# A change to a kernel

A Trainium2 kernel in raw Bass. Each change is traced through the code before it is run; then its result is given, and at the end why.

## The inputs

From the reference program:

~~~python
kernel_name = 'mk_prb_d1_jaxref_r4_622d3a'
~~~

The reference program's inputs, by name, type and shape:

~~~text
L0_attn_x: float32 [4, 2048, 512]
L0_attn_Wq: float32 [512, 512]
L0_attn_Wk: float32 [512, 128]
L0_attn_Wv: float32 [512, 128]
L0_attn_Wo: float32 [512, 512]
L0_ffn_gate_w: float32 [32, 512]
L0_ffn_w_gate_up: float32 [32, 512, 704]
L0_ffn_w_down: float32 [32, 352, 512]
L0_ffn_ws_gate_up: float32 [512, 1408]
L0_ffn_ws_down: float32 [704, 512]
~~~

## The kernel

This version passes the check below. Parts that the changes do not touch are left out, as marked.

~~~python
from contextlib import ExitStack
import concourse.bass as bass
from concourse import mybir
ALU = mybir.AluOpType
ACT = mybir.ActivationFunctionType
AX = mybir.AxisListType
F32 = mybir.dt.float32
F32R = mybir.dt.float32r
BF16 = mybir.dt.bfloat16
U32 = mybir.dt.uint32
ds = bass.ds
P = 128
B, S, D = 4, 2048, 512
T = B * S
NH, NKV, HD = 16, 4, 32
GROUP = NH // NKV
KC = D // P
CH = 512
NT = CH // P
NC = T // CH
JC = S // CH
SCALE = HD ** -0.5
EPS = 1e-5
E, TOPK, NG, TG, CAP, I = 32, 6, 8, 3, 96, 352
# ... lines 25 to 32 left out
NKT = S // P
BG = B * NKV
NEG = -1.0e30
LOWEST = -3.0e38
C_Q, C_K, C_V, C_GU = 0, D, D + P, D + 2 * P
WCOL = C_GU + 2 * ISH
R3 = 3 * HD
R = 3
MROW = GROUP * NKT
# ... lines 42 to 44 left out
def carried(nc, ctx):
    def sb(name, shape, dt=F32):
        return ctx.enter_context(nc.sbuf_tensor(name, shape, dt))
    def sem(name):
        return ctx.enter_context(nc.semaphore(name))
    w_hi, w_lo = sb("w_hi", [P, KC * WCOL], F32R), sb("w_lo", [P, KC * WCOL], F32R)
# ... lines 51 to 55 left out
    return {"w_hi": w_hi[:].rearrange("p (k w) -> p k w", k=KC), "w_lo": w_lo[:].rearrange("p (k w) -> p k w", k=KC),
            "x_hi": x_hi[:], "x_lo": x_lo[:], "y_sb": y_sb[:], "ident": sb("ident", [P, P])[:],
            "x_sb": rows[:, 0:NT * D].rearrange("p (t d) -> p t d", d=D),
            "xn": rows[:, NT * D:2 * NT * D].rearrange("p (t d) -> p t d", d=D),
            "v_f": four[:, 0, :], "v_t": four[:, 1, :].rearrange("p (t d) -> p t d", d=P), "sil": four[:, 2, :],
            "h_sb": four[:, 3, :],
            "qst": [w[:, 0:GROUP * S].rearrange("p (h s) -> p h s", s=S) for w in (w_hi, w_lo)],
            "kst": [x[:].rearrange("p k s -> p (k s)") for x in (x_hi, x_lo)],
            "wgu0": rows[:, 0:WEXP].rearrange("p (k n) -> p k n", k=KC),
            "wdn0": rows[:, WEXP:WEXP + WDN].rearrange("p (k n) -> p k n", n=D),
            "xb": [four[0:CAP, q, :] for q in range(NQ)], "ids": sb("ids", [CAP, E, 2], U32)[:],
            "psum2": [[spare[:, g, q] for q in range(2)] for g in range(2)],
            "num": [four[:, q, :] for q in range(2)], "den": [four[:, 2 + q, :] for q in range(2)],
            "rden": [y_sb[:, q, :] for q in range(2)], "out": [y_sb[:, 2 + q, :] for q in range(2)],
            "qk_in": [[sem(f"qk_in{p}{c}") for c in range(JC)] for p in range(2)],
            "w_in": [sem(f"wgu_in{q}") for q in range(NQ)], "x_in": [sem(f"xb_in{q}") for q in range(NQ)],
            "wo_hi": w_hi[:, 0:KC * D].rearrange("p (k d) -> p k d", k=KC),
            "wo_lo": w_hi[:, KC * D:2 * KC * D].rearrange("p (k d) -> p k d", k=KC),
            "a_hi0": w_hi[:, 2 * KC * D:3 * KC * D].rearrange("p (k d) -> p k d", k=KC),
# ... lines 75 to 80 left out
def load_qk(sp, t, att, i, p, c):
    b = i // 2
    g = 2 * (i % 2) + p
    cols = slice(c * CH, (c + 1) * CH)
    qst, kst, qk_in = att["qst"][p], att["kst"][p], att["qk_in"]
    if isinstance(i, int):
        qh, ql = t["q_hi"][b, g], t["q_lo"][b, g]
        kh, kl = (t[n][b, 0, g * HD:(g + 1) * HD, :] for n in ("k_hi", "k_lo"))
    else:
        qh, ql = (t[n][ds(b, 1), ds(g, 1)].rearrange("o u p s -> (o u p) s") for n in ("q_hi", "q_lo"))
        kh, kl = (t[n][ds(b, 1), :, ds(g * HD, HD), :].rearrange("o u p s -> (o u p) s") for n in ("k_hi", "k_lo"))
    for r, src in enumerate((qh, qh, ql)):
        sp.dma_start(qst[r * HD:(r + 1) * HD, :, cols].bitcast(F32),
                     src[:, cols].rearrange("(h d) s -> d h s", d=HD)).then_inc(qk_in[p][c], 16)
    for r, src in enumerate((kh, kl, kh)):
        sp.dma_start(kst[r * HD:(r + 1) * HD, cols].bitcast(F32), src[:, cols]).then_inc(qk_in[p][c], 16)
def load_weights(sp, t, e, wgu, wdn, w_in):
    sp.dma_start(wgu, t["e_gu"][e].rearrange("(k p) n -> p k n", p=P)).then_inc(w_in, 16)
# ... lines 99 to 109 left out
def stage_a(nc, t, car):
    ctx = ExitStack()
    with ctx:
        def sb(name, shape, dt=F32):
            return ctx.enter_context(nc.sbuf_tensor(name, shape, dt))
        def ps(name, shape):
            return ctx.enter_context(nc.psum_tensor(name, shape, F32))
        def sem(name):
            return ctx.enter_context(nc.semaphore(name))
        w_hi, w_lo, x_hi, x_lo, x_sb, xn, y_sb, ident, v_f, v_t, sil, h_sb = (
# ... lines 120 to 125 left out
        before = sb("before", [P, P], BF16)
# ... lines 127 to 164 left out
        slot = sb("slot", [P, NT, TOPK], U32)
# ... lines 166 to 180 left out
        init_v = sem("init_v")
# ... lines 182 to 193 left out
        y_done = sem("y_done")
# ... lines 195 to 224 left out
        pieces = []
# ... lines 226 to 258 left out
        def _(sp):
            sp.dma_start(ident[:], t["ident"]).then_inc(cst_in, 16)
# ... lines 261 to 264 left out
            sp.wait_ge(init_v, 7)
# ... lines 266 to 275 left out
            def body(c, nxt, nxt2):
                sp.wait_ge(ysb_done, c * NT + 2)
                sp.sem_inc(sp_pass, 1)
# ... lines 279 to 284 left out
                sp.sem_inc(sp_pass, 1)
                sp.wait_ge(qhi_done, c * (NKV + 1) + NKV + 1)
                sp.sem_inc(sp_pass, 1)
# ... lines 288 to 292 left out
                sp.sem_inc(sp_pass, 1)
# ... lines 294 to 422 left out
        def _(dve):
# ... lines 424 to 493 left out
            def body(c, nxt, begin=False):
# ... lines 495 to 540 left out
                dve.sem_inc(dve_pass, 1)
# ... lines 542 to 612 left out
                for i in range(NT):
                    if nxt and i == 2:
                        xlo(c + 1, (2, 3))
                    dve.wait_ge(y_done, c * NT + i + 1)
# ... lines 617 to 624 left out
        def _(pe):
            M = nc.tensor.matmul
# ... lines 627 to 663 left out
            def body(c, nxt):
                pe.wait_ge(xlo_done, c * KC + KC)
                for i, col in enumerate([C_GU, C_V] + [C_Q + g * P for g in range(NKV)] + [C_K]):
# ... lines 667 to 673 left out
                    if i == 1:
                        pe.wait_ge(l_done, c + 1)
                        pe.wait_ge(pos_read, 2 * c)
                        pe.sem_inc(pe_pass, 1)
# ... lines 678 to 706 left out
                for i in range(NT):
# ... lines 708 to 721 left out
                    last.then_inc(y_done, 1)
            pe.wait_ge(cst_in, 48)
            transposes(0)
            pe.wait_ge(init_v, 7)
# ... lines 726 to 728 left out
def maxima_pieces():
    pieces = []
    for qt in range(NKT):
        for h in range(GROUP):
            n = (qt + 1) * P
            for j in range((n + CH - 1) // CH):
                k0, w = j * CH, min(CH, n - j * CH)
                if w == P and j:
                    k0, w = k0 - P, 2 * P
# ... lines 738 to 743 stand in the diff
    def sem(name):
        return ctx.enter_context(nc.semaphore(name))
# ... lines 746 to 755 stand in the diff
    g = 2 * (i % 2) + p
    v = t["v"].rearrange("(b k p) (g d) -> b g p k d", p=P, k=NKT, d=HD)
    v = v[b, g] if isinstance(i, int) else v[ds(b, 1), ds(g, 1)].rearrange("o u p k d -> (o u p) k d")
    sp.dma_start(att["vst"][p][:], v).then_inc(att["v_in"][p], 16)
def stage_m(nc, t, car, att):
    ctx = ExitStack()
    with ctx:
        def sb(name, shape, dt=F32):
            return ctx.enter_context(nc.sbuf_tensor(name, shape, dt))
        def ps(name, shape):
            return ctx.enter_context(nc.psum_tensor(name, shape, F32))
        def sem(name):
            return ctx.enter_context(nc.semaphore(name))
        def two(name, shape, dt=F32):
            return [sb(f"{name}{p}", shape, dt) for p in range(2)]
# ... lines 771 to 778 left out
        xb, ids, ident, y_out, w_in, x_in = (car[n] for n in ("xb", "ids", "ident", "y_out", "w_in", "x_in"))
        qst, kst, mx, neg, negt, bias, ysb = (att[n] for n in ("qst", "kst", "mx", "neg", "negt", "bias", "ysb"))
        gps, ups, yps, xtps, htps = (ps(n, [P, 512]) for n in ("gps", "ups", "yps", "xtps", "htps"))
        mps = ps("mps_m", [P, R, CH])
        cst_in = sem("cst_m")
        init_v = sem("init_m")
# ... lines 785 to 789 left out
        hid_done = sem("hid_done")
        ht_done = sem("ht_psum")
# ... lines 792 to 808 stand in the diff
            sp.dma_start(bias[:, CH - P:CH], t["cmask"]).then_inc(cst_in, 16)
            for n in range(1, NQ):
                load_weights(sp, t, n, wgu[n], wdn[n], w_in[n])
            load_v(sp, t, att, 0, 0)
            for n in range(NQ, E):
                sp.wait_ge(dn_done, n - NQ + 1)
                load_weights(sp, t, n, wgu[n % NQ], wdn[n % NQ], w_in[n % NQ])
                if n % NQ == 0 and n > 3 * NQ:
                    load_qk(sp, t, att, 0, 1, n // NQ - 4)
        @block.gpsimd
        def _(pool):
# ... lines 820 to 823 left out
            def scatter(n):
                pool.wait_ge(y_done, n + 1)
# ... lines 826 to 829 left out
            for n in range(1, E - 1):
# ... lines 831 to 834 left out
                else:
                    pool.wait_ge(y_done, 1)
                    scatter_rows(nc, t, car, ysb, 0)
        @block.scalar
        def _(act):
            def rows(n):
                act.wait_ge(xt_done, n + 1)
                nc.scalar.activation(xbt[n % 2][:].rearrange("p k s -> p (k s)"), xtps[:, 0:KC * CAP],
                                     ACT.Copy).then_inc(xt_read, 1)
            def hidden(n):
                act.wait_ge(ht_done, n + 1)
                nc.scalar.activation(hidt[n % 2][:, 0:IC - 1, :].rearrange("p k s -> p (k s)"),
# ... lines 847 to 866 stand in the diff
        @block.vector
# ... lines 868 to 878 stand in the diff
                dve.wait_ge(m_done, n + 1)
                if d is None:
                    V.tensor_reduce(mx[:, h * NKT + qt, j:j + 1], mps[:, n % R, 0:wr], AX.X,
                                    ALU.max).then_inc(mred_done, 1)
                else:
# ... lines 884 to 889 stand in the diff
                    dve.wait_ge(y_out, 16 * (n - NQ + 1))
                V.tensor_scalar(ysb[n % NQ][:], yps[0:CAP, :], ids[:, n, 1:2].bitcast(F32), None,
                                ALU.mult).then_inc(y_done, 1)
            for e in range(E):
                todo = quota(e)
                for n in todo[:LEAD]:
                    reduce(n)
                dve.wait_ge(sil_done, e + 1)
                dve.wait_ge(u_done, e + 1)
# ... lines 899 to 907 stand in the diff
        @block.tensor
        def _(pe):
            M, TR = nc.tensor.matmul, nc.tensor.transpose
            def piece(n):
                h, qt, j, k0, w, wr, d = pieces[n]
                if h == 0 and j == 0 and qt % NT == 0:
                    pe.wait_ge(qk_in[0][qt // NT], 96)
                if n >= R:
                    pe.wait_ge(mred_done, n + 1)
                M(mps[:, n % R, 0:w], qst[0][0:R3, h, qt * P:(qt + 1) * P], kst[0][0:R3, k0:k0 + w],
                  start=True, stop=True).then_inc(m_done, 1)
            def rows(n):
                q = n % NQ
                pe.wait_ge(x_in[q], 16 * (n // NQ) + 16)
                for k in range(KC):
                    last = TR(xtps[:, k * CAP:(k + 1) * CAP], xb[q][:, k * P:(k + 1) * P], ident[0:CAP, 0:CAP])
# ... lines 924 to 942 left out
            def down(n, k):
                q = n % NQ
                if k == 0:
                    pe.wait_ge(ht_read, n + 1)
                    if n:
                        pe.wait_ge(y_done, n)
# ... lines 949 to 953 left out
            for e in range(E):
                todo = quota(e)
# ... lines 956 to 960 left out
                for n in todo[1:2]:
                    piece(n)
                up(e)
                for n in todo[2:3]:
                    piece(n)
                if e < E - 1:
# ... lines 967 to 975 stand in the diff
                    for n in todo[4 + k:5 + k]:
                        piece(n)
                assert len(todo) <= 4 + IC
# ... lines 979 to 981 left out
def stage_b(nc, t, car, att):
    ctx = ExitStack()
    with ctx:
        def sb(name, shape, dt=F32):
            return ctx.enter_context(nc.sbuf_tensor(name, shape, dt))
        def ps(name, shape):
            return ctx.enter_context(nc.psum_tensor(name, shape, F32))
        def sem(name):
            return ctx.enter_context(nc.semaphore(name))
        def two(name, shape, dt=F32):
# ... lines 992 to 998 stand in the diff
        wo = sb("wo", [P, KC, D])
# ... lines 1000 to 1013 stand in the diff
        rsm_done = sem("rsm_done")
        rec_out = sem("rec_out")
        rden_in = sem("rden_in")
        s_done = sem("s_done")
        exp_done = sem("exp_done")
        sel_done = sem("sel_done")
        pv_done = sem("pv_done")
# ... lines 1021 to 1042 stand in the diff
        lasts = [n for n, (j, kt, r) in enumerate(steps) if r == 3]
        def fourth(f, pr):
# ... lines 1045 to 1062 stand in the diff
            def store(i, p, j):
                b = i // 2
                g = 2 * (i % 2) + p
                a = t["att"]
                a = a[b, g] if isinstance(i, int) else a[ds(b, 1), ds(g, 1)].rearrange("o u p s -> (o u p) s")
                bg = 2 * i + p
                sp.wait_ge(att_done, bg * JC + j + 3)
                sp.dma_start(a[:, j * CH:(j + 1) * CH], out[j % 2][:]).then_inc(att_out, 16)
                sp.wait_ge(att_out, 16 * (bg * JC + j + 2))
            def denominators(n):
                q = n % JC % 2
                sp.wait_ge(den_done, n + 2)
                for h in range(GROUP):
                    sp.dma_start(t["den"][q, h:h + 1], den[q][HD * h:HD * h + 1, :]).then_inc(den_out, 16)
                sp.wait_ge(den_out, 16 * GROUP * (n + 1))
                sp.dma_start(dsm[q][:], t["den"][q].rearrange("h (c e) -> (h c) e", e=EL)).then_inc(dsm_in, 16)
            def reciprocals(n):
# ... lines 1080 to 1083 left out
                for h in range(GROUP):
                    sp.dma_start(rden[q][HD * h:HD * (h + 1), :],
                                 t["rec"][q, h:h + 1].to_broadcast([HD, CH])).then_inc(rden_in, 16)
# ... lines 1087 to 1100 left out
            sp.sem_inc(att_out, 16)
            load_v(sp, t, att, 0, 1)
            for i in range(BG // 2 - 1):
                for p in range(2):
                    blocks(i, p)
                    for c in range(JC):
                        sp.wait_ge(s_done, (2 * i + p) * NU + GROUP * (lasts[-2] + 1 + NT * (c + 1)))
                        load_qk(sp, t, att, i + 1, p, c)
                    sp.wait_ge(pv_done, (2 * i + p) * NK + NK + 8)
# ... lines 1110 to 1112 left out
            sp.wait_ge(s_done, (BG - 1) * NU)
# ... lines 1114 to 1117 left out
        def _(pool):
            def normalize(bg, j):
                pool.wait_ge(rden_in, 16 * GROUP * (bg * JC + j + 1))
                pool.wait_ge(att_out, 16 * (bg * JC + j))
                nc.gpsimd.tensor_tensor(out[j % 2][:], num[j % 2][:], rden[j % 2][:], ALU.mult).then_inc(att_done, 1)
            def group(bg, prev):
                for k in range(NK):
                    if not prev and k == 8:
                        pool.wait_ge(att["ey_done"], E)
                        pool.wait_ge(car["y_out"], 16 * (E - 1))
                        scatter_rows(nc, t, car, att["ysb"], E - 1)
                    if steps[k][2] >= 0:
                        q0 = steps[k][2] * P
                        for pr in range(2):
                            pool.wait_ge(exp_done, bg * NU + GROUP * k + 2 * pr + 2 + R)
# ... lines 1133 to 1137 left out
                    if prev and k == SCALED - 1:
                        normalize(bg - 1, JC - 1)
                    for gi, f in enumerate(fours):
                        G = bg * NF + gi
                        for pr in range(2):
                            acc4 = psum2[gi % 2][pr][:]
                            if k == f + 2:
                                pool.wait_ge(exp_done, bg * NU + GROUP * (f + 1) + 2 * pr + 2 + R)
# ... lines 1146 to 1152 stand in the diff
                                nc.gpsimd.tensor_tensor(acc4, acc4, prb[:, (2 * n + pr) % RP],
                                                        ALU.add).then_inc(add_done, 1)
            pool.sem_inc(att_done, 2)
            pool.wait_ge(att["ey_done"], E - 1)
            pool.wait_ge(car["y_out"], 16 * (E - 2))
            scatter_rows(nc, t, car, att["ysb"], E - 2)
            group(0, False)
            for bg in range(1, BG):
                group(bg, True)
            pool.wait_ge(car["y_out"], 16 * E)
        @block.scalar
        def _(act):
# ... lines 1165 to 1176 stand in the diff
                nc.scalar.activation(num[j % 2][:], ops[:], ACT.Copy).then_inc(num_done, 1)
            def take_denominators(bg, j):
                nc.scalar.activation(den[j % 2][:], dps[:], ACT.Copy).then_inc(den_done, 1)
# ... lines 1180 to 1187 stand in the diff
                    if prev and k == LAG:
                        ended = [(bg - 1, JC - 1)]
                    for chunk in ended:
                        take_outputs(*chunk)
                    if not nxt and C0 <= k < C0 + 2 * KC:
                        n = (k - C0) % KC
                        if k < C0 + KC:
                            act.wait_ge(car["wo_in"], 16)
                            act.wait_ge(s_done, (BG - 1) * NU)
                            nc.scalar.activation(car["wo_hi"][:, n, :], wo[:, n, :], ACT.Copy).then_inc(car["w_hi_c"], 1)
                        else:
                            act.wait_ge(car["a_ld0"], 16)
                            nc.scalar.activation(car["a_hi0"][:, n, :], car["a_in0"][:, n, :].bitcast(F32),
                                                 ACT.Copy).then_inc(car["hi_first"], 1)
                    act.wait_ge(pv_done, bg * NK + k + 1)
# ... lines 1203 to 1210 stand in the diff
                                             bank(bg, GROUP * k + h)[:, q0:CH], ACT.Exp, scale=SCALE).then_inc(exp_done, 1)
                        for chunk in ended:
                            if h == 1:
                                take_denominators(*chunk)
                if not nxt:
                    take_outputs(bg, JC - 1)
                    take_denominators(bg, JC - 1)
            group(0, 0, True, prev=False)
            for bg in range(1, BG - 1):
                group(bg, bg % 2, True)
            group(BG - 1, 1, False)
        @block.vector
# ... lines 1223 to 1240 stand in the diff
            def group(bg, p, nxt, prev=True):
                for k in range(NK):
                    if not nxt and C0 <= k < C0 + 2 * KC:
                        n = (k - C0) % KC
                        if k < C0 + KC:
                            dve.wait_ge(car["w_hi_c"], n + 1)
                            V.tensor_tensor(car["wo_lo"][:, n, :], wo[:, n, :], car["wo_hi"][:, n, :].bitcast(F32),
                                            ALU.subtract).then_inc(car["w_lo_c"], 1)
                        else:
# ... lines 1250 to 1260 stand in the diff
                        invert(bg - 1, JC - 1)
            group(0, 0, True, prev=False)
            for bg in range(1, BG - 1):
                group(bg, bg % 2, True)
            group(BG - 1, 1, False)
# ... lines 1266 to 1289 stand in the diff
            def scores(bg, p, k, h):
# ... lines 1291 to 1303 stand in the diff
                j, kt, r = steps[k]
                q0 = max(r, 0) * P
                pe.wait_ge(exp_done, bg * NU + GROUP * (k + 1) + R)
                if r >= 0:
# ... lines 1308 to 1324 stand in the diff
                                 stop=(r == 3), skip_group_check=True)
# ... lines 1326 to 1336 stand in the diff
                                 start=opens, stop=False, skip_group_check=True)
# ... lines 1338 to 1348 stand in the diff
                        if prev and k + NK == f + DUE:
                            sum_of_four(bg - 1, gi)
                    if k >= LAG:
# ... lines 1352 to 1361 stand in the diff
                            if k == f + DUE:
                                sum_of_four(bg, gi)
# ... lines 1364 to 1370 stand in the diff
                ready(bg, bg % 2)
                group(bg, bg % 2, True)
            ready(BG - 1, 1)
            group(BG - 1, 1, False)
def stage_c(nc, t, car):
    ctx = ExitStack()
    with ctx:
        def sb(name, shape, dt=F32):
            return ctx.enter_context(nc.sbuf_tensor(name, shape, dt))
        def sem(name):
            return ctx.enter_context(nc.semaphore(name))
        def two(name, shape, dt=F32):
            return [sb(f"{name}{p}", shape, dt) for p in range(2)]
# ... lines 1384 to 1389 left out
        LAST = BG * JC - 1
# ... lines 1391 to 1393 left out
        w_lo = car["w_lo_c"]
# ... lines 1395 to 1399 left out
        y_done = sem("yc_done")
# ... lines 1401 to 1416 left out
        def _(sp):
            def body(i, nxt):
                for q in range(NQ):
                    c = NQ * i + q
                    if not nxt and q == NQ - 3:
                        sp.wait_ge(att_done, LAST + 3)
                        sp.dma_start(t["att"][B - 1, NKV - 1, :, (JC - 1) * CH:S], out[LAST % 2]).then_inc(att_out, 16)
                        sp.wait_ge(att_out, 16 * (LAST + 2))
                    if nxt or q < NQ - 2:
                        sp.wait_ge(lo_done, c + 1)
                        sp.sem_inc(sp_pass, 1)
                        load_att(sp, c + 2, q % 2)
                    if nxt or q < NQ - 3:
                        sp.wait_ge(y_st[(q + 3) % NQ], 16 * i + 16)
                        sp.sem_inc(sp_pass, 1)
                        load_base(sp, c + 3, (q + 3) % NQ)
            sp.sem_inc(y_st[NQ - 1], 16)
# ... lines 1434 to 1440 left out
        def _(pool):
            pool.wait_ge(rden_done, NT)
            nc.gpsimd.tensor_tensor(out[LAST % 2], num[LAST % 2], rden[LAST % 2], ALU.mult).then_inc(att_done, 1)
        @block.scalar
        def _(act):
            def high(i, q):
# ... lines 1447 to 1449 left out
                nc.scalar.activation(a_hi[p], a_in[p], ACT.Copy).then_inc(hi_done, 1)
            def store(c, q):
                act.wait_ge(y_done, NT * (c + 1))
                act.dma_start(rows(t["out"], c), y[q][:]).then_inc(y_st[q], 16)
            act.sem_inc(hi_done, 1)
# ... lines 1455 to 1467 left out
        def _(dve):
            V = nc.vector
            dve.sem_inc(lo_done, 1)
# ... lines 1471 to 1473 left out
            def body(i, nxt):
                for q in range(NQ):
# ... lines 1476 to 1479 left out
                    for n in range(NT):
                        dve.wait_ge(o_done, NT * (c + 2) + n + 1)
                        V.tensor_tensor(y[q][:, n, :], ops[:, NT * (q % 2) + n, :], y[q][:, n, :],
                                        ALU.add).then_inc(y_done, 1)
            body(0, True)
            dve.wait_ge(den_done, LAST + 2)
            for part in range(NT):
                cols = slice(part * P, (part + 1) * P)
                V.reciprocal(rden[LAST % 2][:, cols], den[LAST % 2][:, cols]).then_inc(rden_done, 1)
# ... lines 1489 to 1492 left out
        def _(pe):
            pe.sem_inc(o_done, 2 * NT)
            pe.wait_ge(w_lo, KC)
# ... lines 1496 to 1508 left out
def host_constants(np):
    tri = np.tril(np.ones((NG, NG), np.float32), -1).reshape(-1)
    row = np.concatenate([np.arange(E), np.arange(E) * CAP, tri]).astype(np.float32)
# ... lines 1512 to 1516 left out
def host_layout(np, a):
    gu = a["L0_ffn_ws_gate_up"]
    cols = []
# ... lines 1520 to 1536 left out
def kernel(**inputs):
# ... lines 1538 to 1547 left out
    with ExitStack() as ctx:
        car = carried(nc, ctx)
        stage_a(nc, t, car)
        with ExitStack() as inner:
            att = carried_to_b(nc, inner, car)
# ... lines 1553 to 1557 left out
~~~

## The check

Each version is built for the chip and then run in the instruction-level simulator with its race detector on. The run must end, and the outputs must be finite and agree with the reference within bounds. A version can fail by a data race, a semaphore race, a deadlock, NaN or inf, wrong values, a read of memory that it has not written, or a refusal by the build. The simulator fills memory that was never written with NaN and refuses most reads of bytes that still belong to an earlier tile. The race detector takes semaphore waits and drains, with what follows from them, as order. Queue order serves between TensorE's matmuls and transposes, except in the row-tile case below; on another engine it does not order a compute instruction's write after an earlier compute instruction's read, whatever the distance. It also counts as data races, when nothing orders them, two engines on one PSUM bank and 32-partition quadrant, reads included; two matmuls from different row tiles of one tiling mode into one bank and quadrant; and two Pool instructions in which different Q7 cores both read or both write the same 16 partitions, the cores being counted from each operand's start partition. A wait on an engine's compute instruction covers its earlier compute instructions. Most reads of SBUF or PSUM bytes last written under another tensor's name are refused, padding included.

## Change 1, to the kernel above

~~~diff
--- before.py
+++ after.py
@@ -738,6 +738,42 @@
                 d = n - P - k0
                 pieces.append((h, qt, j, k0, max(w, 2 * P), w, d if n - k0 == w else None))
     return pieces
+def attention_steps():
+    steps = [(j, kt, kt - JC * j) for j in range(JC) for kt in range(JC * (j + 1))]
+    return [(j, kt, r if r >= 0 else -1) for j, kt, r in steps]
+AHEAD = 20
+def maxima_by_step():
+    steps, pieces = attention_steps(), maxima_pieces()
+    order = [(k + len(steps) - AHEAD) % len(steps) for k in range(len(steps))]
+    room = [0.75 if steps[k][2] >= 2 else 1.0 for k in order]
+    cost = [64 + piece[5] for piece in pieces]
+    first = []
+    for x in range(len(steps)):
+        share = sum(room[:x]) / sum(room) * sum(cost)
+        first.append(sum(1 for n in range(len(pieces)) if sum(cost[:n + 1]) <= share + 1))
+    return first + [len(pieces)]
+def block_ends():
+    return [max(n for n, piece in enumerate(maxima_pieces()) if piece[1] // NT == c) for c in range(JC)]
+def negate_block(dve, att, mred, c):
+    n = c % JC
+    V = dve
+    neg, negt, mx = att["neg"], att["negt"], att["mx"]
+    dve.wait_ge(att["mred_done"], mred)
+    V.tensor_reduce(neg[:, c % 2, 0:GROUP * NT].rearrange("p (h q) -> p h q", q=NT),
+                    mx[:].rearrange("p (h q) j -> p h q j", q=NKT)[:, :, n * NT:(n + 1) * NT, :], AX.X,
+                    ALU.max, negate=True).then_inc(att["neg_done"], 1)
+    dve.wait_ge(att["neg_done"], c + 1)
+    if c >= 2:
+        dve.wait_ge(att["c_in"], 16 * NT * (c - 1))
+    V.transpose(negt[:, c % 2, :], neg[:, c % 2, :]).then_inc(att["turned"], 1)
+def maxima_row(act, att, p, c):
+    n = c % JC
+    act.wait_ge(att["turned"], c + 1)
+    act.wait_ge(att["c_in"], 16 * NT * c)
+    for x in range(NT):
+        row = att["qst"][p][R3:R3 + 1, :, n * CH:(n + 1) * CH].rearrange("o h (q x r) -> (o h) q x r", x=NT, r=HD)
+        act.dma_start(row[:, :, x, :].bitcast(F32),
+                      att["negt"][HD * x:HD * x + GROUP * NT, c % 2, :].bitcast(F32)).then_inc(att["c_in"], 16)
 def carried_to_b(nc, ctx, car):
     def sb(name, shape, dt=F32):
         return ctx.enter_context(nc.sbuf_tensor(name, shape, dt))
@@ -746,10 +782,10 @@
     def two(name, shape, dt=F32):
         return [sb(f"{name}{p}", shape, dt) for p in range(2)]
     return {"qst": car["qst"], "kst": car["kst"],
-            "vst": two("vst", [P, NKT, HD]), "mx": sb("mx", [P, MROW, JC]), "neg": sb("neg", [P, MROW]),
-            "negt": sb("negt", [MROW, P], F32R), "bias": sb("bias", [P, CH]),
+            "vst": two("vst", [P, NKT, HD]), "mx": sb("mx", [P, MROW, JC]), "neg": sb("neg", [P, 2, HD], F32R),
+            "negt": sb("negt", [P, 2, HD], F32R), "bias": sb("bias", [P, CH]),
             "ysb": [sb(f"ysb{q}", [CAP, D]) for q in range(NQ)], "qk_in": car["qk_in"],
-            "v_in": [sem("v_in0"), sem("v_in1")], "c_in": sem("c_in"), "c_done": sem("c_done"),
+            "v_in": [sem("v_in0"), sem("v_in1")], "c_in": sem("c_in"), "neg_done": sem("neg_done"), "turned": sem("turned"),
             "m_done": sem("m_done"), "mred_done": sem("mred_done"), "ey_done": sem("ey_done")}
 def load_v(sp, t, att, i, p):
     b = i // 2
@@ -792,17 +828,16 @@
         ht_read = sem("ht_done")
         dn_done = sem("dn_done")
         dve_pass = sem("dve_pass_m")
-        qk_in, c_in, c_done, m_done, mred_done, y_done = (
-            att[n] for n in ("qk_in", "c_in", "c_done", "m_done", "mred_done", "ey_done"))
+        qk_in, m_done, mred_done, y_done = (att[n] for n in ("qk_in", "m_done", "mred_done", "ey_done"))
         pieces = maxima_pieces()
-        NM = len(pieces)
-        LAST = E - 3
+        NM = maxima_by_step()[AHEAD]
+        ends = [n for n in block_ends() if n < NM]
+        LAST = E - 2
         def upto(e):
             return NM * e // (LAST + 1)
         def quota(e):
             return list(range(upto(e), upto(e + 1))) if e <= LAST else []
         LEAD = 2
-        TAIL = E - 2
         block = ctx.enter_context(nc.Block())
         @block.sync
         def _(sp):
@@ -847,20 +882,15 @@
                                      htps[:, 0:(IC - 1) * CAP], ACT.Copy)
                 nc.scalar.activation(hidt[n % 2][0:IT, IC - 1, :], htps[0:IT, (IC - 1) * CAP:IC * CAP],
                                      ACT.Copy).then_inc(ht_read, 1)
-            act.sem_inc(c_done, 1)
-            act.sem_inc(c_in, 16)
             rows(0)
             for n in range(E):
                 if n:
                     hidden(n - 1)
                 act.wait_ge(g_done, n + 1)
                 nc.scalar.activation(sil[n % 2][:], gps[0:CAP, 0:I], ACT.Silu).then_inc(sil_done, 1)
-                if n == TAIL:
-                    act.wait_ge(m_done, NM + 1)
-                    act.wait_ge(c_in, 16)
-                    nc.scalar.activation(negt[:], mps[0:MROW, NM % R, 0:P], ACT.Copy).then_inc(c_done, 1)
-                    act.wait_ge(c_done, 2)
-                    act.dma_start(qst[0][R3:R3 + 1, :, :].bitcast(F32), negt[:].bitcast(F32)).then_inc(c_in, 16)
+                for c, end in enumerate(ends):
+                    if n and end in quota(n - 1):
+                        maxima_row(act, att, 0, c)
                 if n < E - 1:
                     rows(n + 1)
             hidden(E - 1)
@@ -868,11 +898,12 @@
         def _(dve):
             V = nc.vector
             V.memset(mx[:], LOWEST).then_inc(init_v, 1)
+            V.memset(neg[:].bitcast(F32), 0.0).then_inc(init_v, 1)
             V.memset(bias[:, 0:CH - P], 0.0).then_inc(init_v, 1)
             for p in range(2):
                 V.memset(kst[p][R3:R3 + 1, :].bitcast(F32), 1.0).then_inc(init_v, 1)
             dve.wait_ge(cst_in, 16)
-            dve.wait_ge(init_v, 4)
+            dve.wait_ge(init_v, 5)
             dve.sem_inc(mred_done, R)
             def reduce(n):
                 h, qt, j, k0, w, wr, d = pieces[n]
@@ -884,6 +915,8 @@
                     dve.sem_inc(dve_pass, 1)
                     V.tensor_tensor_reduce(mps[:, n % R, 0:wr], mps[:, n % R, 0:wr], bias[:, CH - wr:CH], 1.0, LOWEST,
                                            ALU.add, ALU.max, mx[:, h * NKT + qt, j:j + 1]).then_inc(mred_done, 1)
+                if n in ends:
+                    negate_block(V, att, n + 1 + R, ends.index(n))
             def weighted(n):
                 dve.wait_ge(dn_done, n + 1)
                 if n >= NQ:
@@ -899,9 +932,6 @@
                 V.tensor_tensor(hid[e % 2][:], sil[e % 2][:], ups[0:CAP, 0:I], ALU.mult).then_inc(hid_done, 1)
                 for n in todo[LEAD:]:
                     reduce(n)
-                if e == LAST:
-                    dve.wait_ge(mred_done, NM + R)
-                    V.tensor_reduce(neg[:], mx[:], AX.X, ALU.max, negate=True).then_inc(mred_done, 1)
                 if e:
                     weighted(e - 1)
             weighted(E - 1)
@@ -967,9 +997,6 @@
                     rows(e + 1)
                 for n in todo[3:4]:
                     piece(n)
-                if e == TAIL:
-                    pe.wait_ge(mred_done, NM + 1 + R)
-                    TR(mps[0:MROW, NM % R, 0:P], neg[:], ident[:]).then_inc(m_done, 1)
                 for k in range(IC):
                     if e:
                         down(e - 1, k)
@@ -992,7 +1019,7 @@
             return [sb(f"{name}{p}", shape, dt) for p in range(2)]
         LAG = 2
         RP = 16
-        qst, kst, vst, mx, neg, negt, bias = (att[n] for n in ("qst", "kst", "vst", "mx", "neg", "negt", "bias"))
+        qst, kst, vst, mx, bias = (att[n] for n in ("qst", "kst", "vst", "mx", "bias"))
         psum2, num, den, rden, out, ident = (car[n] for n in ("psum2", "num", "den", "rden", "out", "ident"))
         prb = sb("prb", [P, RP, 2, CH])
         ones = sb("ones_b", [P, HD])
@@ -1000,14 +1027,14 @@
         EL = GROUP * CH // P
         dsm = two("dsm", [P, EL])
         rsm = two("rsm", [P, EL])
-        C0 = 16
+        C0 = 24
         sps = ps("sps", [P, R, CH])
         mps = ps("mps", [P, R, CH])
         ops = ps("ops", [P, CH])
         dps = ps("dps", [P, CH])
         init_v = sem("init_b")
-        qk_in, v_in, c_in, c_done, m_done, mred_done = (
-            att[n] for n in ("qk_in", "v_in", "c_in", "c_done", "m_done", "mred_done"))
+        qk_in, v_in, c_in, m_done, mred_done = (
+            att[n] for n in ("qk_in", "v_in", "c_in", "m_done", "mred_done"))
         att_out, att_done, den_done = (car[n] for n in ("att_out", "att_done", "den_done"))
         den_out = sem("den_out")
         dsm_in = sem("dsm_in")
@@ -1021,22 +1048,24 @@
         add_done = sem("add_done")
         ones_done = sem("ones_done")
         num_done = sem("num_done")
-        steps = [(j, kt, kt - JC * j) for j in range(JC) for kt in range(JC * (j + 1))]
+        steps = attention_steps()
         NK = len(steps)
         NU = GROUP * NK
-        steps = [(j, kt, r if r >= 0 else -1) for j, kt, r in steps]
         fours = [n for n, (j, kt, r) in enumerate(steps) if r < 0 and kt % 4 == 0]
         NF = len(fours)
         ADDS = 6
         END = BG - 1
+        OPEN = GROUP * (NK - AHEAD + 1)
+        def direct(bg, gi):
+            return bg == END and fours[gi] >= NK - AHEAD + 4
         def added(bg, gi, n):
-            if bg == END:
-                return ADDS * END * NF + (ADDS - 2) * gi + n
-            return ADDS * (bg * NF + gi) + n
+            fewer = sum(2 for g in range(gi) if direct(bg, g))
+            return ADDS * (bg * NF + gi) - fewer + n
         def bank(bg, u):
-            if bg == END and u % (2 * R) >= R:
-                return mps[:, u % (2 * R) - R, :]
-            return sps[:, u % (2 * R if bg == END else R), :]
+            if bg == END and u >= OPEN:
+                w = (u - OPEN) % (2 * R)
+                return mps[:, w, :] if w < R else sps[:, (OPEN + w) % R, :]
+            return sps[:, u % R, :]
         DUE = 9
         INVERTED, SCALED = LAG + 5, LAG + 8
         diag = [n for n, (j, kt, r) in enumerate(steps) if r >= 0]
@@ -1045,18 +1074,14 @@
             return f + 4 + (pr if f + 4 in diag else 0)
         pieces = maxima_pieces()
         NM = len(pieces)
-        MI = NM + 1
-        M1 = 37
-        work = [1.0 * (CH - max(r, 0) * P) + (1.1 if steps[k - LAG][2] < 0 else 1.6) *
-                (CH - max(steps[k - LAG][2], 0) * P) + CH for k, (j, kt, r) in enumerate(steps)][:M1]
-        cost = [64 + piece[5] for piece in pieces]
-        def upto(k):
-            share = sum(work[:k]) / sum(work) * sum(cost)
-            return sum(1 for n in range(NM) if sum(cost[:n + 1]) <= share + 1)
-        first = [upto(k) for k in range(M1)] + [NM] * (NK - M1 + 1)
-        def quota(k):
-            return range(first[k], first[k + 1])
-        MFIN = M1
+        ends = block_ends()
+        first = maxima_by_step()
+        def maxima(bg, k):
+            if k >= NK - AHEAD:
+                x = k - (NK - AHEAD)
+                return [(bg + 1, n) for n in range(first[x], first[x + 1])] if bg < END else []
+            x = k + AHEAD
+            return [(bg, n) for n in range(first[x], first[x + 1])]
         block = ctx.enter_context(nc.Block())
         @block.sync
         def _(sp):
@@ -1146,7 +1171,7 @@
                                 pool.wait_ge(ones_done, 2 * G + pr + 1)
                                 nc.gpsimd.tensor_tensor(acc4, prb[:, (2 * f + pr) % RP],
                                                         prb[:, (2 * (f + 1) + pr) % RP], ALU.add).then_inc(add_done, 1)
-                            elif k == f + 3 or (k == fourth(f, pr) and bg < END):
+                            elif k == f + 3 or (k == fourth(f, pr) and not direct(bg, gi)):
                                 n = f + 2 if k == f + 3 else f + 3
                                 pool.wait_ge(exp_done, bg * NU + GROUP * n + 2 * pr + 2 + R)
                                 pool.wait_ge(add_done, added(bg, gi, 2 * (n - f - 2) + pr + 1))
@@ -1165,12 +1190,6 @@
             act.sem_inc(exp_done, R)
             act.sem_inc(num_done, 1)
             act.sem_inc(den_done, 1)
-            def maxima(bg, p):
-                act.wait_ge(m_done, bg * MI + MI)
-                act.wait_ge(c_in, 16 * bg + 16)
-                nc.scalar.activation(negt[:], mps[0:GROUP * NKT, NM % R, 0:P], ACT.Copy).then_inc(c_done, 1)
-                act.wait_ge(c_done, bg + 2)
-                act.dma_start(qst[p][R3:R3 + 1, :, :].bitcast(F32), negt[:].bitcast(F32)).then_inc(c_in, 16)
             def take_outputs(bg, j):
                 act.wait_ge(pv_done, bg * NK + lasts[j] + 1 + 8)
                 act.wait_ge(att_done, bg * JC + j + 1)
@@ -1180,8 +1199,10 @@
             def group(bg, p, nxt, prev=True):
                 for k, (j, kt, r) in enumerate(steps):
                     q0 = max(r, 0) * P
-                    if nxt and k == MFIN + 2:
-                        maxima(bg + 1, 1 - p)
+                    for back in (2,):
+                        for g, n in maxima(bg, k - back) if k >= back else maxima(bg - 1, NK + k - back) if bg else []:
+                            if n in ends:
+                                maxima_row(act, att, g % 2, JC * g + ends.index(n))
                     ended = []
                     if k - LAG - 1 in lasts:
                         ended = [(bg, lasts.index(k - LAG - 1))]
@@ -1203,8 +1224,9 @@
                     kk = k - RP // 2
                     gi = [n for n, f in enumerate(fours) if f <= kk % NK < f + 4]
                     if gi and (kk >= 0 or prev):
-                        taken = (2, 2, 4, 6 if bg < END or kk < 0 else 4)[kk % NK - fours[gi[0]]]
-                        act.wait_ge(add_done, added(bg - 1 if kk < 0 else bg, gi[0], taken))
+                        of = bg - 1 if kk < 0 else bg
+                        taken = (2, 2, 4, 4 if direct(of, gi[0]) else 6)[kk % NK - fours[gi[0]]]
+                        act.wait_ge(add_done, added(of, gi[0], taken))
                     for h in range(GROUP):
                         act.wait_ge(s_done, bg * NU + GROUP * k + h + 1)
                         nc.scalar.activation(prb[:, (2 * k + h // 2) % RP, h % 2, q0:CH],
@@ -1223,18 +1245,18 @@
         def _(dve):
             V = nc.vector
             V.memset(ones[:], 1.0).then_inc(init_v, 1)
-            def reduce(bg, p, n):
+            def reduce(bg, n):
                 h, qt, j, k0, w, wr, d = pieces[n]
-                dve.wait_ge(m_done, bg * MI + n + 1)
+                slot = (bg * NM + n) % R
+                dve.wait_ge(m_done, bg * NM + n + 1)
                 if d is None:
-                    V.tensor_reduce(mx[:, h * NKT + qt, j:j + 1], mps[:, n % R, 0:wr], AX.X,
+                    V.tensor_reduce(mx[:, h * NKT + qt, j:j + 1], mps[:, slot, 0:wr], AX.X,
                                     ALU.max).then_inc(mred_done, 1)
                 else:
-                    V.tensor_tensor_reduce(mps[:, n % R, 0:wr], mps[:, n % R, 0:wr], bias[:, CH - wr:CH], 1.0, LOWEST,
+                    V.tensor_tensor_reduce(mps[:, slot, 0:wr], mps[:, slot, 0:wr], bias[:, CH - wr:CH], 1.0, LOWEST,
                                            ALU.add, ALU.max, mx[:, h * NKT + qt, j:j + 1]).then_inc(mred_done, 1)
-            def negate(bg):
-                dve.wait_ge(mred_done, bg * MI + NM + R)
-                V.tensor_reduce(neg[:], mx[:], AX.X, ALU.max, negate=True).then_inc(mred_done, 1)
+                if n in ends:
+                    negate_block(V, att, bg * NM + n + 1 + R, JC * bg + ends.index(n))
             def invert(bg, j):
                 dve.wait_ge(dsm_in, 16 * (bg * JC + j + 1))
                 V.reciprocal(rsm[j % 2][:], dsm[j % 2][:]).then_inc(rsm_done, 1)
@@ -1250,11 +1272,8 @@
                             dve.wait_ge(car["hi_first"], n + 1)
                             V.tensor_tensor(car["a_lo0"][:, n, :], car["a_in0"][:, n, :].bitcast(F32),
                                             car["a_hi0"][:, n, :].bitcast(F32), ALU.subtract).then_inc(car["lo_first"], 1)
-                    if nxt:
-                        for n in quota(k):
-                            reduce(bg + 1, 1 - p, n)
-                        if k == MFIN:
-                            negate(bg + 1)
+                    for g, n in maxima(bg, k):
+                        reduce(g, n)
                     if k - INVERTED in lasts:
                         invert(bg, lasts.index(k - INVERTED))
                     if prev and k == INVERTED - 1:
@@ -1266,24 +1285,14 @@
         @block.tensor
         def _(pe):
             M, TR = nc.tensor.matmul, nc.tensor.transpose
-            def piece(bg, p, n):
+            def piece(bg, n):
                 h, qt, j, k0, w, wr, d = pieces[n]
+                p, N = bg % 2, bg * NM + n
                 if h == 0 and j == 0 and qt % NT == 0:
-                    c = qt // NT
-                    pe.wait_ge(qk_in[p][c], 96 * (bg // 2) + 96)
-                if n < R and n % R == NM % R:
-                    pe.wait_ge(c_done, bg + 1)
-                elif n < R:
-                    before = max(m for m in range(NM) if m % R == n)
-                    pe.wait_ge(mred_done, bg * MI + before + 1 - MI + R)
-                else:
-                    pe.wait_ge(mred_done, bg * MI + n + 1)
-                out = mps[:, n % R, :]
-                M(out[:, 0:w], qst[p][0:R3, h, qt * P:(qt + 1) * P], kst[p][0:R3, k0:k0 + w],
+                    pe.wait_ge(qk_in[p][qt // NT], 96 * (bg // 2) + 96)
+                pe.wait_ge(mred_done, N + 1)
+                M(mps[:, N % R, 0:w], qst[p][0:R3, h, qt * P:(qt + 1) * P], kst[p][0:R3, k0:k0 + w],
                   start=True, stop=True).then_inc(m_done, 1)
-            def turn(bg, p):
-                pe.wait_ge(mred_done, bg * MI + MI + R)
-                TR(mps[0:GROUP * NKT, NM % R, 0:P], neg[:], ident[:]).then_inc(m_done, 1)
             pe.wait_ge(init_v, 1)
             pe.sem_inc(pv_done, 8)
             pe.sem_inc(ones_done, 4)
@@ -1291,13 +1300,18 @@
                 j, kt, r = steps[k]
                 q0 = min(max(r, 0) * P, CH - 2 * P)
                 u = GROUP * k + h
-                if bg == END and u >= 2 * R:
-                    before = u - 2 * R
-                elif bg < END and u >= R:
-                    before = u - R
+                if kt == 0 and h == 0:
+                    pe.wait_ge(c_in, 16 * NT * (JC * bg + j + 1))
+                if bg == END and OPEN <= u < OPEN + R:
+                    pe.wait_ge(mred_done, BG * NM + R)
                 else:
-                    before = max(m for m in range(NU) if m % R == u % R) - NU
-                pe.wait_ge(exp_done, bg * NU + before + 1 + R)
+                    if bg == END and u >= OPEN + R:
+                        before = u - 2 * R
+                    elif u >= R:
+                        before = u - R
+                    else:
+                        before = max(m for m in range(NU) if m % R == u % R) - NU
+                    pe.wait_ge(exp_done, bg * NU + before + 1 + R)
                 M(bank(bg, u)[:, q0:CH], kst[p][0:R3 + 1, kt * P:(kt + 1) * P],
                   qst[p][0:R3 + 1, h, j * CH + q0:(j + 1) * CH], start=True, stop=True).then_inc(s_done, 1)
             def output(bg, p, k):
@@ -1308,17 +1322,15 @@
                     pe.wait_ge(sel_done, bg * 2 * len(diag) + 2 * diag.index(k) + 2)
                 if kt == 0:
                     pe.wait_ge(num_done, bg * JC + j + 1)
-                if bg < END:
-                    direct, opens = r >= 0, r == 0 and j <= 1
-                else:
-                    direct, opens = r >= 0 or kt % 4 == 3, kt == (3 if j else 0)
+                alone = any(k == f + 3 and direct(bg, gi) for gi, f in enumerate(fours))
+                opens = r == 0 and j <= 1 or alone and kt == 3
                 if opens:
                     pe.wait_ge(den_done, bg * JC + j + 1)
                 for h in range(GROUP):
                     last = M(ops[HD * h:HD * (h + 1), q0:CH], vst[p][:, kt, :],
                              prb[:, (2 * k + h // 2) % RP, h % 2, q0:CH], start=(kt == 0), stop=(r == 3),
                              skip_group_check=True)
-                if direct:
+                if r >= 0 or alone:
                     for h in range(GROUP):
                         last = M(dps[HD * h:HD * (h + 1), q0:CH], ones[:],
                                  prb[:, (2 * k + h // 2) % RP, h % 2, q0:CH], start=opens,
@@ -1326,11 +1338,11 @@
                 last.then_inc(pv_done, 1)
             def sum_of_four(bg, gi):
                 j, kt, _ = steps[fours[gi]]
-                opens = kt == 0 and j > 1 and bg < END
+                opens = kt == 0 and j > 1 and not direct(bg, gi)
                 if opens:
                     pe.wait_ge(den_done, bg * JC + j + 1)
                 for pr in range(2):
-                    pe.wait_ge(add_done, added(bg, gi, (ADDS if bg < END else ADDS - 2) - 1 + pr))
+                    pe.wait_ge(add_done, added(bg, gi, (ADDS - 2 if direct(bg, gi) else ADDS) - 1 + pr))
                     for hh in range(2):
                         h = 2 * pr + hh
                         last = M(dps[HD * h:HD * (h + 1), :], ones[:], psum2[gi % 2][pr][:, hh, :],
@@ -1338,11 +1350,11 @@
                     last.then_inc(ones_done, 1)
             def group(bg, p, nxt, prev=True):
                 for k in range(NK):
-                    todo = list(quota(k)) if nxt else []
+                    todo = maxima(bg, k)
                     for h in range(GROUP):
                         scores(bg, p, k, h)
-                        for n in todo[h:h + 1]:
-                            piece(bg + 1, 1 - p, n)
+                        for g, n in todo[h:h + 1]:
+                            piece(g, n)
                     for gi, f in enumerate(fours):
                         if k == f + DUE:
                             sum_of_four(bg, gi)
@@ -1352,10 +1364,8 @@
                         output(bg, p, k - LAG)
                     elif prev:
                         output(bg - 1, 1 - p, NK + k - LAG)
-                    for n in todo[GROUP:]:
-                        piece(bg + 1, 1 - p, n)
-                    if nxt and k == MFIN:
-                        turn(bg + 1, 1 - p)
+                    for g, n in todo[GROUP:]:
+                        piece(g, n)
                 if not nxt:
                     for k in range(NK, NK + LAG):
                         for gi, f in enumerate(fours):
@@ -1364,7 +1374,6 @@
                         output(bg, p, k - LAG)
             def ready(bg, p):
                 pe.wait_ge(v_in[p], 16 * (bg // 2) + 16)
-                pe.wait_ge(c_in, 16 * bg + 32)
             ready(0, 0)
             group(0, 0, True, prev=False)
             for bg in range(1, BG - 1):
~~~

### Trace

1. Hunks in order.
 - Helpers: `attention_steps`, `maxima_by_step`, `block_ends`, `negate_block` (DVE; `mx`, `neg`, `negt`, sems `neg_done`, `turned`) and `maxima_row` (ACT DMAs into row R3 of `qst`, sem `c_in`).
 - `carried_to_b`: `neg` and `negt` become [P,2,32] F32R; `c_done` goes; `neg_done` and `turned` come.
 - `stage_m`: fewer pieces, `ends`, LAST=30, an added memset; the PE turn and ACT copy go.
 - `stage_b`: C0=24, `direct`, `added`, `bank`, OPEN, the `maxima` schedule, per-chunk `c_in` waits, and `mps` slots counted across groups.

2. Counts. Steps per j are 4, 8, 12, 16, so NK=40 and NU=160; lasts are 3, 11, 23, 39. Pieces are 4·4·(1+2+3+4)=160, and block ends are 15, 47, 95, 159. Cost totals 81408, cumulative by block 6144, 22016, 47104, 81408. Room totals 38, and the first 20 entries sum to 19, so the share at x=20 is 40704. qt 8..10 bring the cumulative to 40192 and one more piece gives 40768, so `first[20]`=84. Stage m runs pieces 0..83 with `ends`=[15,47].

3. Does every piece run once? `maxima(bg,k)` for k≥20 gives x=0..19 for bg+1; for k<20 it gives x=20..39 for bg. Group 0 starts at x=20, n=84, where stage m stopped. END returns nothing for k≥20. Closed.

4. Slots. After stage m, `m_done`=84 and `mred_done`=3+84=87. Piece N=84 waits 85 and its reduce waits `m_done` 85. In general N+1 = R+(N-3)+1, so the reduce of N-3 is finished before its slot is rewritten. 160%3=1, but piece and reduce both use (bg·160+n)%3. Closed by `pe.wait_ge(mred_done, N + 1)`.

5. `negate_block`, c=0 (stage m, n=15): waits `mred_done` 19, which is 16 reduces plus 3. It writes `neg[:,0,0:16]`, waits `neg_done` 1 and transposes. Columns 16..31 come from the new memset; init increments are mx, neg, bias and two kst, five in all, matching `dve.wait_ge(init_v, 5)`. For c=2 the reduce rewrites `neg` slot 0, read by transpose 0. DVE queue order would not suffice, but the `mred_done` wait (bg 0: 96+3) is on a DVE increment later than that transpose and so covers it. `negt` slot 0 is rewritten after `c_in` ≥ 64, all four DMAs of c=0. Closed.

6. Does the next group's reduce overwrite `mx` before the negate has read it? Piece N=160 waits `mred_done` 161, which follows the block-0 negate, and reduce 160 waits on that matmul. Later blocks have the same chain. Closed.

7. Layout. A DVE transpose works on independent 32×32 blocks, as the Trainium skill's VectorE page says. So negt[32x+c', r] = neg[32x+r, c'] with c'=4h+q. The destination is `(q x r)`, token q·128+x·32+r within chunk n, which is qt·128+partition. The order (h,q,r) agrees with 16 partitions by 32. Shapes 4×4×32 and 16×32 differ but hold 512 elements each.

8. Is the destination AP legal? `(o h)` folds a size-one partition dim into h, leaving a leading step of 2048 elements inside partition 96. The Trainium skill's DMA page says the DGE takes the partition from dim 0. Whether this size-one fold keeps its meaning depends on how the builder forms the pattern, which the printed lines do not show. This stays as residual doubt. The F32R output of a max reduce is a smaller doubt: it is four bytes wide and not an additive accumulation.

9. `c_in`. `maxima_row(c)` waits 64c before issuing, so one block of four DMAs is in flight at a time and full multiples of 64 are unambiguous. PE waits 64(4bg+j+1) at kt==0. bg 0 j=0 needs 64 and j=1 needs 128, both from stage m. Closed.

10. Timing. Block 2 ends at x=23 (21.75 to 22.5 straddles 21.99), step 3; ACT sends it at k=5 and PE needs it at step 12. Block 3 ends at step 19; ACT at 21, PE at 24. For the next group, block 0 ends at step 23 (ACT 25) and block 1 at step 30 (ACT 32). ACT k=5 waits on DVE step 3, whose pieces need at most exps of step 3. No cycle. In stage m, piece 15 is in quota 5 with ACT at n=6, and piece 47 in quota 17 with ACT at 18; neither quota needs later ACT work.

11. Does the row DMA overwrite a row still being read? It writes the buffer of two groups earlier. ACT at k=25 has already waited `s_done` of the present group, after those scores on PE. Pieces read only 0:R3. `load_qk` touches rows below 96 and waits for step 27 or later, past the last piece of that group at step 19. Closed.

12. END banks. OPEN=84. u=84..86 take mps 0..2 after `mred_done` 2563, exactly 16·160+3. u=87..89 take sps 0..2 and wait for exp of 81..83, which held those banks. u=90 returns to mps 0 after exp 84. ACT uses the same `bank`. DVE's last reduces are at step 19, before PE's step 21, so the wait resolves.

13. Sums. fours are 4, 12, 16, 24, 28, 32; `direct` holds in END for the last three. Pool then adds four times instead of six, and `added` subtracts 2 per earlier direct one. `sum_of_four` waits counts 3 and 4, the adds of pr 0 and 1. Step f+3 is summed by PE through `alone`. For j=3, `alone and kt == 3` opens at output(27), issued at k=29, before the sum at 33; the last sum comes at 41, ahead of output(39). For j=2 the sum at 21 opens. ACT reuse of an f+3 slot is held by `pv_done` through step k-8. Closed.

14. C0=24 spans steps 24..31 of END, which uses `qst[1]`. Writes into w_hi (`qst[0]`) wait `s_done` 15·160. Closed.

15. Weighing. No race, wrong count or cycle follows from the printed lines. The riskiest new access is the row DMA into `qst`; its timing closes with `pe.wait_ge(c_in, 16 * NT * (JC * bg + j + 1))`. The folded partition dim and the F32R reduce remain doubts about the build or addressing. The forecast is a pass.

Verdict before the run: it passes the check (chance of passing: 71 in 100).

### Result

The version was refused by the build.

~~~text
AssertionError: Cannot rearrange SBTensorHandle or PSumTensorHandle across different partitions
  line 1562, in kernel: stage_m(nc, t, car, att)
  line 873, in stage_m: @block.scalar
  line 893, in _: maxima_row(act, att, 0, c)
  line 774, in maxima_row: row = att["qst"][p][R3:R3 + 1, :, n * CH:(n + 1) * CH].rearrange("o h (q x r) -> (o h) q x r", x=NT, r=HD)
~~~

## Trying a fix

The message refuses the `rearrange` in `maxima_row`, reached from `stage_m`. `qst[p][R3:R3 + 1, ...]` is an SBUF view with one partition; `(o h)` makes the partition axis absorb the free axis h. Step 8 raised this only as a doubt; the size-one axis is no exemption. The change introduced that line. The repair must keep `o` as the partition axis and preserve the order h, q, r. One DMA per head does so: four source partitions starting at `HD * x + NT * h`, 32 columns each, meet `[1, 4, 32]`. Splitting the sixteen source partitions into two axes is then never needed. A block now posts 16 DMAs, hence 256 instead of 64 on `c_in`, so all three waits need the factor GROUP. The printed DRAM folds in `load_qk` and `load_v` are another case.

~~~diff
--- before.py
+++ after.py
@@ -765,14 +765,15 @@
     dve.wait_ge(att["neg_done"], c + 1)
     if c >= 2:
-        dve.wait_ge(att["c_in"], 16 * NT * (c - 1))
+        dve.wait_ge(att["c_in"], 16 * GROUP * NT * (c - 1))
     V.transpose(negt[:, c % 2, :], neg[:, c % 2, :]).then_inc(att["turned"], 1)
 def maxima_row(act, att, p, c):
     n = c % JC
     act.wait_ge(att["turned"], c + 1)
-    act.wait_ge(att["c_in"], 16 * NT * c)
-    for x in range(NT):
-        row = att["qst"][p][R3:R3 + 1, :, n * CH:(n + 1) * CH].rearrange("o h (q x r) -> (o h) q x r", x=NT, r=HD)
-        act.dma_start(row[:, :, x, :].bitcast(F32),
-                      att["negt"][HD * x:HD * x + GROUP * NT, c % 2, :].bitcast(F32)).then_inc(att["c_in"], 16)
+    act.wait_ge(att["c_in"], 16 * GROUP * NT * c)
+    for h in range(GROUP):
+        row = att["qst"][p][R3:R3 + 1, h, n * CH:(n + 1) * CH].rearrange("o (q x r) -> o q x r", x=NT, r=HD)
+        for x in range(NT):
+            act.dma_start(row[:, :, x, :].bitcast(F32),
+                          att["negt"][HD * x + NT * h:HD * x + NT * (h + 1), c % 2, :].bitcast(F32)).then_inc(att["c_in"], 16)
 def carried_to_b(nc, ctx, car):
     def sb(name, shape, dt=F32):
@@ -1302,5 +1303,5 @@
                 u = GROUP * k + h
                 if kt == 0 and h == 0:
-                    pe.wait_ge(c_in, 16 * NT * (JC * bg + j + 1))
+                    pe.wait_ge(c_in, 16 * GROUP * NT * (JC * bg + j + 1))
                 if bg == END and OPEN <= u < OPEN + R:
                     pe.wait_ge(mred_done, BG * NM + R)
~~~

No axis is folded into the partition axis any more, and each DMA moves 128 elements on both sides in the same order. All three waits count 256 per block; `c_in` reaches 16384 after 64 blocks, a larger count than before. Remaining risks are that total, the build's handling of the size-one leading axis, and a fault in the F32R reduce or transpose that the refusal hid. The schedule itself closed in the trace, so a pass is likelier than not. Chance of passing: 66 in 100.

The patched version was refused by the build.

~~~text
DOES NOT COMPILE: (StreamTranspose: I-3058)Source Kernel "kernel:"File "kernel.py",line 768 [INTERNAL_ERROR] [NCC_IXCG864] ISA check failed
 6# 0x00005560D5FFB59B in bin/walrus_driver
[cut]
~~~

### A second try, on top of the first

The first fault is gone: the `rearrange` refusal no longer appears and the build reaches code generation, where a second fault that it hid shows. `StreamTranspose: I-3058` at line 768 failed an ISA check; 3058 is the instruction's number, and the cut message names no operand rule. The only vector transpose printed is in `negate_block`. Its patterns are plain: 128 partitions by 32 columns, four 32×32 blocks each way, unit step, both operands in SBUF. What stands out is the dtype: the change made `neg` F32R, as `negt` already was. The type is therefore the likely fault. A transpose only moves 32-bit words, so both operands can be viewed as F32, as the memset and row DMA already do. The reduce must stay F32R, since it likely supplies the rounding for the matmul.

~~~diff
--- before.py
+++ after.py
@@ -766,5 +766,5 @@
     if c >= 2:
         dve.wait_ge(att["c_in"], 16 * GROUP * NT * (c - 1))
-    V.transpose(negt[:, c % 2, :], neg[:, c % 2, :]).then_inc(att["turned"], 1)
+    V.transpose(negt[:, c % 2, :].bitcast(F32), neg[:, c % 2, :].bitcast(F32)).then_inc(att["turned"], 1)
 def maxima_row(act, att, p, c):
     n = c % JC
~~~

With F32 views the transpose moves the same bytes between the same addresses, so values, waits and counts stay as they were. The rounding done by the F32R reduce survives unchanged. The cut message leaves the rejected field unnamed, so the dtype is an inference. The simulator has not yet run, and the larger `c_in` total or the row DMA could still fail there. The traced order and the plain shapes favour a pass. Chance of passing: 77 in 100.

The patched version passed the check.

The run confirms that the patched version builds and passes, though it was not run on a chip. Only the transpose's views differ from the refused version, so its dtype was the second fault. The patch cures both faults for the check. It gives up the four DMAs per block for sixteen. Whether "The reduce must stay F32R", and whether that reduce rounds at all, no run tested; the reduce as F32R was accepted.

## Why change 1 failed

The builder refuses a rearrange that merges a free axis into the partition dimension of a view of an `SBTensorHandle` or `PSumTensorHandle`, even when that dimension has size one. The rule comes from the message. Before the change the row DMA wrote `qst[0][R3:R3 + 1, :, :].bitcast(F32)`, a slice with no regrouping, so the partition dimension stayed alone.

The second rule comes from the runs: the build's ISA check refuses a vector transpose whose operands are F32R and accepts the same one on F32 views. Before the change TensorE turned `neg`, which was F32, through PSUM, and ScalarE's copy wrote the F32R `negt`; no vector transpose met that type here.

On a chip. The build refuses this version, so no program exists and nothing reaches a chip.

The trace in hindsight. Step 8 stood on the right line and asked the right question, but closed it as "residual doubt", saying that the printed lines do not show how the builder forms the pattern. Step 15 then forecast a pass over it. The printed code gave warning: the other folds of that form, `"o u p s -> (o u p) s"` and `"o u p k d -> (o u p) k d"`, are applied to DRAM tensors `t[...]`, while the printed SBUF rearranges keep `p` alone in front.

Step 7 checked the transpose's blocks, token order and element counts, and its figures hold, but it did not ask whether the instruction takes F32R. Step 8 raised F32R only for the reduce, which the build accepted, and passed over the transpose, which it refused. The `.bitcast(F32)` on the memset and on the row DMA showed the way to a plain view. Step 9's count of 64 per block was right for four DMAs; the patched version issues sixteen.

To carry over. When a change rearranges an SBUF or PSUM view, check that the partition dim stays alone in dim 0, even at size one. When it brings in a new instruction or changes an operand's dtype, check that the instruction takes the operands' dtype as well as their shape.
